# A change to a kernel

A Trainium2 kernel in raw Bass. Each change is traced through the code before it is run; then its result is given, and at the end why.

## The inputs

From the reference program:

~~~python
kernel_name = 'mk_seq_postln_d1_jaxref_r8_15bff9'
_drawn_inputs = setup_inputs
def setup_inputs(seed: int=0):
    np.random.seed(seed)
    _w = jnp.asarray
    def _L0_attn_setup():
        import jax, jax.numpy as jnp
        import numpy as np
        B, S, E, H = (2, 256, 128, 16)
        D = E // H
        key = jax.random.key(seed)
        k1, k2, k3 = jax.random.split(key, 3)
        x = jax.random.normal(k1, (B, S, E), dtype=jnp.float32)
        lim_qkv = np.sqrt(6.0 / (E + 3 * E)).astype(np.float32)
        lim_out = np.sqrt(6.0 / (E + E)).astype(np.float32)
        w_qkv = jax.random.uniform(k2, (E, 3 * E), jnp.float32, -lim_qkv, lim_qkv)
        w_out = jax.random.uniform(k3, (E, E), jnp.float32, -lim_out, lim_out)
        return {'x': x, 'w_qkv': w_qkv, 'w_out': w_out}
    _L0_attn_in = _L0_attn_setup()
    def _L0_ffn_setup():
        import jax, jax.numpy as jnp
        import numpy as np
        B, S = (4, 256)
        D_MODEL, D_FF, N_EXPERTS, TOP_K = (128, 512, 8, 2)
        T = B * S
        CAPACITY_FACTOR, MIN_CAP = (1.25, 4)
        CAP = max(int(CAPACITY_FACTOR * (T * TOP_K / N_EXPERTS)), MIN_CAP)
        key = jax.random.key(seed)
        ks = jax.random.split(key, 6)
        def w(k, shape, fan):
            return jax.random.normal(k, shape, jnp.float32) * fan ** (-0.5)
        return {'x': jax.random.normal(ks[0], (B, S, D_MODEL), jnp.float32), 'Wr': w(ks[1], (D_MODEL, N_EXPERTS), D_MODEL), 'W1': w(ks[2], (N_EXPERTS, D_MODEL, D_FF), D_MODEL), 'b1': jnp.zeros((N_EXPERTS, D_FF), jnp.float32), 'W2': w(ks[3], (N_EXPERTS, D_FF, D_MODEL), D_FF), 'b2': jnp.zeros((N_EXPERTS, D_MODEL), jnp.float32), 'fw1': w(ks[4], (D_MODEL, D_FF), D_MODEL), 'fb1': jnp.zeros((D_FF,), jnp.float32), 'fw2': w(ks[5], (D_FF, D_MODEL), D_FF), 'fb2': jnp.zeros((D_MODEL,), jnp.float32)}
    _L0_ffn_in = _L0_ffn_setup()
    _d = {'L0_attn_x': _L0_attn_in['x'], 'L0_attn_w_qkv': _L0_attn_in['w_qkv'], 'L0_attn_w_out': _L0_attn_in['w_out'], 'L0_ffn_Wr': _L0_ffn_in['Wr'], 'L0_ffn_W1': _L0_ffn_in['W1'], 'L0_ffn_b1': _L0_ffn_in['b1'], 'L0_ffn_W2': _L0_ffn_in['W2'], 'L0_ffn_b2': _L0_ffn_in['b2'], 'L0_ffn_fw1': _L0_ffn_in['fw1'], 'L0_ffn_fb1': _L0_ffn_in['fb1'], 'L0_ffn_fw2': _L0_ffn_in['fw2'], 'L0_ffn_fb2': _L0_ffn_in['fb2']}
    _x0 = _d['L0_attn_x']
    _d['L0_attn_x'] = jax.random.normal(jax.random.fold_in(jax.random.key(seed), 1), (16, 512, 128), dtype=_x0.dtype)
    del _x0
    return _d
def setup_inputs(seed=0):
    import zlib
    import numpy as np
    out = dict(_drawn_inputs(seed))
    spreads = {'L0_ffn_b1': (0.0, 0.46),
     'L0_ffn_b2': (0.0, 0.316),
     'L0_ffn_fb1': (0.0, 0.1),
     'L0_ffn_fb2': (0.0, 0.1)}
    factors = {}
    for name, (base, spread) in spreads.items():
        noise = np.random.default_rng([zlib.crc32(name.encode()), seed]).standard_normal(out[name].shape)
        drawn = base * np.exp(spread * noise) if base else spread * noise
        out[name] = jnp.asarray(drawn.astype(out[name].dtype))
    for name, factor in factors.items():
        out[name] = (out[name] * factor).astype(out[name].dtype)
    return out
~~~

## The kernel

This version passes the check below. Parts that the changes do not touch are left out, as marked.

~~~python
from contextlib import ExitStack
import concourse.bass as bass
from concourse import mybir
F32 = mybir.dt.float32
BF16 = mybir.dt.bfloat16
U32 = mybir.dt.uint32
ALU = mybir.AluOpType
ACT = mybir.ActivationFunctionType
AX = mybir.AxisListType
P = 128
BATCH, S, E = 16, 512, 128
H = 16
D = E // H
ST = S // P
SCALE = 1.0 / float(D) ** 0.5
PARTS = 3
QK_ROWS = PARTS * PARTS * D
RG = P // 2
TAIL = QK_ROWS - RG
PAIRS = H // 2
HALF = H // 2
HP = PAIRS // 2
GROUP = 4
NG = H // GROUP
VW = 32
LEAD = 12
DRAIN = H - LEAD
BANKS = 3
RING_BANKS = 4
SPARE_BANK = RING_BANKS - 1
TILES_B = H * ST
FIRST = 1
SOON = HP // 2
UNITS = NG * ST
EPS = 1e-5
TWO_ONES = 1.0 + 0x3F80 / 2.0 ** 23
def attention(nc, ctx, block, x_dram, wqkv_dram, wout_dram, xT_dram, ident, ident_dram, z, moments, rstd, attn_last, w_r, early_loads, choice_rows, zero):
    def sb(name, shape, dt):
        return ctx.enter_context(nc.sbuf_tensor(name, shape, dt))
    def ps(name, shape):
        return ctx.enter_context(nc.psum_tensor(name, shape, F32))
    def sem(name):
        return ctx.enter_context(nc.semaphore(name))
    rows_dram = nc.dram_tensor("qk_rows", [2, 2, PARTS, PARTS, D, H, S], BF16, kind="Internal").ap()
    w_qkv = sb("w_qkv", [P, 3 * E], F32)
    w_out = sb("w_out", [P, E], F32)
    xT = [sb(f"xT{i}", [P, S], F32) for i in range(2)]
    part = [sb(f"part{i}", [P, PARTS, S], BF16) for i in range(2)]
    whole = [sb(f"whole{i}", [P, S], F32) for i in range(2)]
    rest_ = [sb(f"rest{i}", [P, S], F32) for i in range(2)]
    q_main = [sb(f"q_main{i}", [P, PAIRS, S], BF16) for i in range(2)]
    k_main = [sb(f"k_main{i}", [P, PAIRS, S], BF16) for i in range(2)]
    q_tail = [sb(f"q_tail{i}", [P, PAIRS, S], BF16) for i in range(2)]
# ... lines 54 to 56 left out
    max_part = [sb(f"max_part{i}", [HALF * ST, PARTS, P], BF16) for i in range(2)]
# ... lines 58 to 68 left out
    outT = sb("outT", [P, S], F32)
# ... lines 70 to 87 left out
    misc_rd = sem("misc_rd")
# ... lines 89 to 99 left out
    mpart3 = sem("mpart3")
    mrow_in = [sem("mrow_in0"), sem("mrow_in1")]
    stats_done = sem("stats_done")
    aggr_done = sem("aggr_done")
    moments_kept = sem("moments_kept")
    z_staged = sem("z_staged")
    z_kept = sem("z_kept")
    inv_done = sem("inv_done")
    w_r_zero = sem("w_r_zero")
    early_in = sem("early_in")
    minus_half_set = sem("minus_half_set")
    zero_set = sem("zero_set")
    choice_zeroed = sem("choice_zeroed")
    rstd_done = sem("rstd_done")
    x_tok = x_dram.rearrange("b (t p) e -> b p t e", p=P)
    AT = {"norm1": 2, "outT": 3, "max1": 4, "proj": 6, "q": 7, "k": 9, "norm0": 10, "max0": 12, "v": 14}
    STATS, AGGREGATE = AT["k"], AT["v"]
    TASK = {u: task for task, u in AT.items()}
    PRO = 6
    PER_BATCH = len(AT)
    def by_half(b):
        return v_ones[b][:, :, :, :].rearrange("p t (q s j) w -> p (t q) s j w", s=2, j=GROUP)
    def maxima_for(b, c, u):
        if u < H - LEAD:
            return b, c, (u + LEAD) // 2
        if b < BATCH - 1:
            return b + 1, 1 - c, (u - (H - LEAD)) // 2
        return None
    def rows_of(parity):
        return slice(RG * parity, RG * parity + RG)
    def parity_of(slot):
        return FIRST if slot == 0 else 1 - FIRST
    RING = []
    for u in range(UNITS):
        n = GROUP * u
        task = [("misc", u)] if u in TASK else []
# ... lines 136 to 139 left out
    def exp_bank(b, n):
        return ring_ps[:, (len(RING) * b + exp_place[n]) % RING_BANKS, :]
    def task_bank(b, u):
        return ring_ps[:, (len(RING) * b + task_place[u]) % RING_BANKS, :]
    def first_bank(n):
        return ring_ps[:, (SPARE_BANK - n) % RING_BANKS, :]
    spare_bank = ring_ps[:, SPARE_BANK, :]
    def last_in_bank(b, place):
        place -= RING_BANKS
        while b > 0 or place >= 0:
            of = b if place >= 0 else b - 1
            kind, i = RING[place % len(RING)]
            if kind == "exp" or has(TASK[i], of):
                return kind, of, i
            place -= RING_BANKS
        return None, 0, 0
    def before_bank(n):
        return n - BANKS + 1 if n >= BANKS else n - (TILES_B - 1) % BANKS if n == 0 else n - BANKS
    def has(task, b):
        if task in ("norm1", "outT", "proj"):
            return b > 0
        if task in ("q", "k"):
            return b < BATCH - 2
        if task in ("max0", "v"):
            return b < BATCH - 1
        return True
    def tasks_before(b, u):
        n = sum(1 for v in TASK if v < u and has(TASK[v], b))
        if b >= 1:
            late = 2 if b == BATCH - 1 else 0
            return PRO + PER_BATCH * b - 3 - late + n
        return PRO + n
    def batches(body):
        for b in range(BATCH):
            body(b, b % 2)
    end = tasks_before(BATCH - 1, UNITS)
    def parts_to_dram(eng, b, c, qk):
        eng.wait_ge(parts_done, 2 * b + qk + 1)
        by_copy = rows_dram[c, qk].rearrange("n m d h s -> m (d h) n s" if qk == 0 else "m n d h s -> m (d h) n s")
        for copy in range(PARTS):
            eng.dma_start(by_copy[copy], part[qk][:, :, :]).then_inc(parts_out, 16)
    def first_load(eng, qk):
        eng.wait_ge(parts_out, 32 * PARTS)
        main = (q_main[0], k_main[0])[qk]
        src = rows_dram[0, qk].rearrange("n m d h s -> (n m d) h s")
        for parity in range(2):
            eng.dma_start(main[rows_of(parity), 0:SOON, :], src[0:RG, parity * HP:parity * HP + SOON, :]).then_inc(first_in, 16)
    def rest_load(eng):
        for qk, main in enumerate((q_main[0], k_main[0])):
            src = rows_dram[0, qk].rearrange("n m d h s -> (n m d) h s")
            for parity in range(2):
                eng.dma_start(main[rows_of(parity), SOON:HP, :], src[0:RG, parity * HP + SOON:parity * HP + HP, :]
                              ).then_inc(stack_in[0][0], 16)
        eng.wait_ge(tails_set, 2)
        for qk, tail in enumerate((q_tail[0], k_tail[0])):
            src = rows_dram[0, qk].rearrange("n m d h s -> (n m d) h s")
            for parity in range(2):
                eng.dma_start(tail[RG * parity:RG * parity + TAIL, 0:HP, :], src[RG:QK_ROWS, parity * HP:(parity + 1) * HP, :]
                              ).then_inc(stack_in[0][0], 16)
    def stack_load(eng, b, c, half, qks):
        eng.wait_ge(parts_out, 32 * PARTS * (b + 1))
        for qk in qks:
            main, tail = ((q_main[c], q_tail[c]), (k_main[c], k_tail[c]))[qk]
            src = rows_dram[c, qk].rearrange("n m d h s -> (n m d) h s")
            for parity in range(2):
                hs = slice(half * HALF + parity * HP, half * HALF + (parity + 1) * HP)
                ps_ = slice(half * HP, (half + 1) * HP)
                eng.dma_start(main[rows_of(parity), ps_, :], src[0:RG, hs, :]).then_inc(stack_in[c][half], 16)
                eng.dma_start(tail[RG * parity:RG * parity + TAIL, ps_, :], src[RG:QK_ROWS, hs, :]
                              ).then_inc(stack_in[c][half], 16)
    @block.sync
    def _(sp):
        sp.dma_start(xT[0][:, :], xT_dram[0]).then_inc(first_x, 16)
        sp.dma_start(ident[:, :], ident_dram).then_inc(load_ident, 16)
        sp.dma_start(w_out[:, :], wout_dram).then_inc(load_out, 16)
        def rows(b, c, half):
            sp.wait_ge(mpart3, 2 * b + half + 1)
            for parity in range(2):
                for n in range(PARTS):
                    row = RG * parity + TAIL + n
                    sp.dma_start(q_tail[c][row:row + 1, half * HP:(half + 1) * HP, :],
                                 max_part[half][HP * ST * parity:HP * ST * (parity + 1), n, :]).then_inc(mrow_in[half], 16)
        parts_to_dram(sp, 0, 0, 0)
        first_load(sp, 0)
        sp.wait_ge(first_in, 64)
        rest_load(sp)
        sp.wait_ge(stack_in[0][0], 128)
        stack_load(sp, 0, 0, 1, (0, 1))
        for qk in (0, 1):
            parts_to_dram(sp, 1, 1, qk)
        sp.wait_ge(tails_set, 4)
        stack_load(sp, 1, 1, 0, (0, 1))
        stack_load(sp, 1, 1, 1, (0, 1))
        rows(0, 0, 0)
        sp.wait_ge(w_r_zero, 1)
        for dst, src in early_loads:
            sp.dma_start(dst, src).then_inc(early_in, 16)
        def body(b, c):
            sp.dma_start(z[:, b * ST:(b + 1) * ST, 0:E], x_tok[b]).then_inc(load_z[c], 16)
            rows(b, c, 1)
            if b == 0:
                sp.wait_ge(zero_set, 1)
            each = 2 * TILES // BATCH
            sp.dma_start(choice_rows[:, b * each:(b + 1) * each, :], zero[:, :].unsqueeze(1).to_broadcast([P, each, E])
                         ).then_inc(choice_zeroed, 16)
            if b < BATCH - 2:
                for qk in (0, 1):
                    parts_to_dram(sp, b + 2, c, qk)
            if b < BATCH - 1:
                rows(b + 1, 1 - c, 0)
            if b < BATCH - 2:
                sp.wait_ge(scores_b, TILES_B * b + TILES_B // 2)
                stack_load(sp, b + 2, c, 0, (0, 1))
                sp.wait_ge(scores_b, TILES_B * b + TILES_B)
                stack_load(sp, b + 2, c, 1, (0, 1))
# ... lines 255 to 259 left out
    def _(pool):
# ... lines 261 to 271 left out
        def rest(b, qk):
            nc.gpsimd.tensor_tensor(rest_[qk][:, :], whole[qk][:, :], part[qk][:, 0, :], ALU.subtract).then_inc(rest_done, 1)
        def part3(b, qk):
            pool.wait_ge(part2_done, 2 * b + qk + 1)
            nc.gpsimd.tensor_tensor(part[qk][:, 2, :], rest_[qk][:, :], part[qk][:, 1, :],
                                    ALU.subtract).then_inc(parts_done, 1)
        def split(b, qk):
            pool.wait_ge(misc_rd, tasks_before(b - 2, AT["q" if qk == 0 else "k"]) + 1)
            pool.wait_ge(parts_out, 32 * PARTS * b)
            pool.wait_ge(parts_done, 2 * (b - 1) + qk + 1)
            nc.gpsimd.tensor_copy(part[qk][:, 0, :], whole[qk][:, :]).then_inc(part1_done, 1)
            pool.wait_ge(part1_done, 2 * (b - 2) + qk + 1)
            rest(b, qk)
            pool.wait_ge(rest_done, 2 * b + qk + 1)
            nc.gpsimd.tensor_copy(part[qk][:, 1, :], rest_[qk][:, :]).then_inc(part2_done, 1)
            part3(b, qk)
        def root(b):
            ts = slice(b * ST, (b + 1) * ST)
            if b == 0:
                pool.wait_ge(minus_half_set, 1)
            pool.wait_ge(moments_kept, b + 1)
            nc.gpsimd.tensor_tensor(rstd[:, ts], moments[:, ts, 1], minus_half[:, :], ALU.pow).then_inc(rstd_done, 1)
        def sum_z(b, c):
            pool.wait_ge(load_z[c], 8 * (b - c) + 16)
            pool.wait_ge(misc_rd, tasks_before(b + 1, AT["proj"]) + 1)
            if b >= 1:
                pool.wait_ge(stats_done, b)
            zb = z[:, b * ST:(b + 1) * ST, 0:E]
            nc.gpsimd.tensor_tensor(z_stage[:, :, :], zb, attn_out[:, :, :], ALU.add).then_inc(z_staged, 1)
            pool.wait_ge(z_staged, b + 1)
            nc.gpsimd.tensor_tensor(zb, zb, attn_out[:, :, :], ALU.add).then_inc(z_kept, 1)
        pool.wait_ge(parts_done, 2)
        for qk in (0, 1):
            pool.wait_ge(misc_rd, 3 + qk + 1)
            rest(1, qk)
        for qk in (0, 1):
            part3(1, qk)
        def body(b, c):
            if b < BATCH - 2:
                pool.wait_ge(misc_wr, 3 if b == 0 else tasks_before(b - 1, AT["v"]) + 1)
                pool.dma_start(xT[c][:, :], xT_dram[b + 2]).then_inc(load_x[c], 16)
            if b > 0:
                sum_z(b - 1, 1 - c)
            for qk in (0, 1):
                if b < BATCH - 2:
                    split(b + 2, qk)
            if b > 0:
                root(b - 1)
        batches(body)
    @block.tensor
    def _(pe):
        def claim(b, place):
            kind, of, i = last_in_bank(b, place)
            if kind == "exp":
                pe.wait_ge(exp_done, TILES_B * of + i + 1)
            elif kind == "misc":
                pe.wait_ge(misc_rd, tasks_before(of, i) + 1)
            else:
                pe.wait_ge(misc_rd, PRO)
        def t_qk(b, c, bank, qk):
            if b == 0:
                pe.wait_ge(first_x, 16)
            else:
                pe.wait_ge(load_x[c], 8 * (b + c))
            nc.tensor.matmul(bank, w_qkv[:, qk * E:(qk + 1) * E], xT[c][:, :],
                             start=True, stop=True).then_inc(misc_wr, 1)
        def t_v(c, bank):
            for t in range(ST):
                last = nc.tensor.matmul(bank[:, t * P:(t + 1) * P], xT[c][:, t * P:(t + 1) * P],
                                        w_qkv[:, 2 * E:3 * E], start=True, stop=True)
            last.then_inc(misc_wr, 1)
        def t_max(b, half, bank):
            pe.wait_ge(max_done, 64 * b + 32 * half + 32)
            nc.tensor.transpose(bank[0:HALF * ST, 0:P], neg_max[half][:, :, :, :].rearrange("p a q t -> p (a q t)"),
                                ident[:, :]).then_inc(misc_wr, 1)
        def t_norm(b, half, bank):
            pe.wait_ge(raw_done, 2 * b + half + 1)
            for t in range(ST):
                last = nc.tensor.transpose(bank[:, t * P:(t + 1) * P], out_raw[half][:, t * P:(t + 1) * P],
                                           ident[:, :])
            last.then_inc(misc_wr, 1)
        def t_outT(c, bank):
            for t in range(ST):
                last = nc.tensor.transpose(bank[:, t * P:(t + 1) * P],
                                           out_tok[c][:, t, :, :].rearrange("p h d -> p (h d)"), ident[:, :])
            last.then_inc(misc_wr, 1)
        def t_proj(bank):
            for t in range(ST):
                last = nc.tensor.matmul(bank[:, t * P:(t + 1) * P], outT[:, t * P:(t + 1) * P], w_out[:, :],
                                        start=True, stop=True)
            last.then_inc(misc_wr, 1)
        def stacks_ready(b, c, half):
            pe.wait_ge(stack_in[c][half], 64 * (b - c) + 128)
        def score_max(b, c, pair, t, slot):
            n = 2 * (ST * pair + t) + slot
            if b > 0 or n >= BANKS:
                pe.wait_ge(max_done, TILES_B * b + before_bank(n))
            rows = rows_of(parity_of(slot))
            nc.tensor.matmul(max_ps[:, n % BANKS, :], q_main[c][rows, pair, t * P:(t + 1) * P],
                             k_main[c][rows, pair, :], start=True, stop=True).then_inc(scores_a, 1)
        def score_exp(b, c, u, j):
            g, t = u // ST, u % ST
            n = GROUP * u + j
            claim(b, exp_place[n])
            nc.tensor.matmul(exp_bank(b, n), k_main[c][rows_of(j % 2), 2 * g + j // 2, t * P:(t + 1) * P],
                             q_main[c][rows_of(j % 2), 2 * g + j // 2, :], start=True, stop=False)
        def score_tail(b, c, u, j):
            g, t = u // ST, u % ST
            n = GROUP * u + j
            if u % (UNITS // 2) == 0 and j == 0:
                pe.wait_ge(mrow_in[u // (UNITS // 2)], 96 * b + 96)
            nc.tensor.matmul(exp_bank(b, n), k_tail[c][rows_of(j % 2), 2 * g + j // 2, t * P:(t + 1) * P],
                             q_tail[c][rows_of(j % 2), 2 * g + j // 2, :], start=False, stop=True).then_inc(scores_b, 1)
        def pv(b, v_slot, u):
            g, t = u // ST, u % ST
            pe.wait_ge(exp_done, TILES_B * b + GROUP * u + GROUP)
            if u % HALF == 0 and (b, u) != (0, 0):
                pe.wait_ge(raw_done, 2 * b + u // HALF)
            for j in range(GROUP):
                mm = nc.tensor.matmul(pv_ps[VW * j:VW * (j + 1), :], v_ones[v_slot][:, t, g * GROUP + j, :],
                                      probs[u % 2][:, j, :], start=(u % HALF == 0), stop=(u % HALF == HALF - 1))
            mm.then_inc(pv_done, 1)
        pe.wait_ge(load_qkv, 16)
        for b in (0, 1):
            for i, product in enumerate(("q", "k", "v")[:3 if b == 0 else 2]):
                n = 3 * b + i
                if n >= RING_BANKS:
                    pe.wait_ge(misc_rd, n - RING_BANKS + 1)
                if product == "v":
                    t_v(b, first_bank(n))
                else:
                    t_qk(b, b, first_bank(n), 0 if product == "q" else 1)
        pe.wait_ge(load_ident, 16)
        for pair in range(LEAD // 2):
            if pair == 0:
                pe.wait_ge(first_in, 64)
            elif pair == SOON:
                stacks_ready(0, 0, 0)
            elif pair == HP:
                stacks_ready(0, 0, 1)
            for t in range(ST):
                for slot in range(2):
                    score_max(0, 0, pair, t, slot)
            if pair == HP:
                pe.wait_ge(misc_rd, PRO - 1)
                t_max(0, 0, spare_bank)
        def chunk(b, c, u, i, ahead):
            t = u % 2 * 2 + i
            score_exp(b, c, u, 2 * i)
            if ahead is not None:
                score_max(*ahead, t, 0)
            score_tail(b, c, u, 2 * i)
            score_exp(b, c, u, 2 * i + 1)
            if ahead is not None:
                score_max(*ahead, t, 1)
            score_tail(b, c, u, 2 * i + 1)
        def side_task(b, c, u, task):
            claim(b, task_place[u])
            bank = task_bank(b, u)
            if task == "q":
                t_qk(b + 2, c, bank, 0)
            elif task == "k":
                t_qk(b + 2, c, bank, 1)
            elif task == "v":
                t_v(1 - c, bank)
            elif task == "max0":
                t_max(b + 1, 0, bank)
            elif task == "max1":
                t_max(b, 1, bank)
            elif task == "norm1":
                t_norm(b - 1, 1, bank)
            elif task == "outT":
                t_outT(1 - c, bank)
            elif task == "proj":
                if b == 1:
                    pe.wait_ge(load_out, 16)
                t_proj(bank)
            else:
                t_norm(b, 0, bank)
        def body(b, c):
            for u in range(UNITS):
                ahead = maxima_for(b, c, u)
                if ahead is not None and ahead[2] % HP == 0 and u % 2 == 0:
                    stacks_ready(ahead[0], ahead[1], ahead[2] // HP)
                task = TASK.get(u)
                task = task if task is not None and has(task, b) else ""
                chunk(b, c, u, 0, ahead)
                if task and not task.startswith("max"):
                    side_task(b, c, u, task)
                chunk(b, c, u, 1, ahead)
                if task.startswith("max"):
                    side_task(b, c, u, task)
                if u > 0:
                    pv(b, c, u - 1)
                elif b > 0:
                    pv(b - 1, 1 - c, UNITS - 1)
        batches(body)
        pv(BATCH - 1, 1, UNITS - 1)
        pe.wait_ge(misc_rd, end)
        t_norm(BATCH - 1, 1, spare_bank)
        pe.wait_ge(misc_rd, end + 1)
        t_outT(1, spare_bank)
        pe.wait_ge(misc_rd, end + 2)
        t_proj(spare_bank)
    @block.scalar
    def _(act):
        def exps(b, u, heads):
            if 0 in heads and 16 * b + u >= 2:
                act.wait_ge(pv_done, 16 * b + u - 1)
            for j in heads:
                n = GROUP * u + j
                act.wait_ge(scores_b, TILES_B * b + n + 1)
                nc.scalar.activation(probs[u % 2][:, j, :], exp_bank(b, n), ACT.Exp,
                                     scale=SCALE).then_inc(exp_done, 1)
        def e_part1(qk, count, bank):
            act.wait_ge(misc_wr, count + 1)
            nc.scalar.copy(part[qk][:, 0, :], bank)
        def e_whole(b, qk, count, bank):
            act.wait_ge(misc_wr, count + 1)
            if b >= 1:
                act.wait_ge(rest_done, 2 * (b - 1) + qk + 1)
            nc.scalar.copy(whole[qk][:, :], bank).then_inc(misc_rd, 1)
        def e_part2(b, qk):
            act.wait_ge(rest_done, 2 * b + qk + 1)
            nc.scalar.copy(part[qk][:, 1, :], rest_[qk][:, :]).then_inc(part2_done, 1)
        def e_v(c, count, bank):
            act.wait_ge(misc_wr, count + 1)
            split = bank.rearrange("p (a s j d) -> p a s j d", s=2, j=GROUP, d=D)
            for sub in range(2):
                last = nc.scalar.copy(by_half(c)[:, :, sub, :, sub * (D + 1):sub * (D + 1) + D], split[:, :, sub, :, :])
            last.then_inc(misc_rd, 1)
        def e_max(b, half, count, bank):
            act.wait_ge(misc_wr, count + 1)
            if b >= 1:
                act.wait_ge(mrow_in[half], 96 * b)
            nc.scalar.copy(max_part[half][:, 0, :], bank[0:HALF * ST, 0:P]).then_inc(mpart1, 1)
        def e_outT(count, bank):
            act.wait_ge(misc_wr, count + 1)
            nc.scalar.copy(outT[:, :], bank).then_inc(misc_rd, 1)
        def e_z(b, count, bank):
            act.wait_ge(misc_wr, count + 1)
            if b >= 1:
                act.wait_ge(z_kept, b)
            nc.scalar.copy(attn_out[:, :, :], bank.rearrange("p (t e) -> p t e", t=ST)).then_inc(misc_rd, 1)
        def e_raw(b, half, count):
            act.wait_ge(pv_done, UNITS * b + HALF * half + HALF)
            act.wait_ge(misc_wr, count)
            nc.scalar.copy(out_raw[half][:, :], pv_ps[:, :]).then_inc(raw_done, 1)
# ... lines 520 to 524 left out
        act.wait_ge(v_ones_set, 2)
        act.wait_ge(misc_rd, 2)
        e_v(0, 2, first_bank(2))
        first_load(act, 1)
        act.wait_ge(parts_out, 32 * PARTS)
        for qk in (0, 1):
            e_part1(qk, 3 + qk, first_bank(3 + qk))
# ... lines 532 to 551 left out
        def body(b, c):
            for u in range(UNITS):
                task = TASK.get(u)
                task = task if task is not None and has(task, b) else ""
                exps(b, u, (0, 1))
                if task and not task.startswith("max"):
                    side_copy(b, c, u, task)
                exps(b, u, (2, 3))
                if task.startswith("max"):
                    side_copy(b, c, u, task)
                if u == HALF:
                    e_raw(b, 0, tasks_before(b, 0))
                elif u == 0 and b > 0:
                    e_raw(b - 1, 1, tasks_before(b, 0))
# ... lines 566 to 571 left out
    def _(dve):
        def maximum(b, pair, t, slot):
            n = 2 * (ST * pair + t) + slot
            dve.wait_ge(scores_a, TILES_B * b + n + 1)
            if pair % HP == 0 and t == 0 and slot == 0 and b >= 1:
                dve.wait_ge(mpart1, 2 * b - 1 + pair // HP)
            nc.vector.tensor_reduce(neg_max[pair // HP][:, parity_of(slot), pair % HP, t:t + 1], max_ps[:, n % BANKS, :],
                                    AX.X, ALU.max, negate=True).then_inc(max_done, 1)
        def max_rest1(b, half, bank):
            n = 2 * b + half
            dve.wait_ge(mpart1, n + 1)
            nc.vector.tensor_tensor(max_rest[half][:, 0, :], bank[0:HALF * ST, 0:P], max_part[half][:, 0, :], ALU.subtract
                                    ).then_inc(misc_rd, 1)
        def max_part2(b, half, count):
            dve.wait_ge(misc_rd, count + 1)
            nc.vector.tensor_copy(max_part[half][:, 1, :], max_rest[half][:, 0, :]).then_inc(mpart2, 1)
        def max_part3(b, half):
            dve.wait_ge(mpart2, 2 * b + half + 1)
            nc.vector.tensor_tensor(max_part[half][:, 2, :], max_rest[half][:, 0, :], max_part[half][:, 1, :], ALU.subtract
                                    ).then_inc(mpart3, 1)
        def by_head(bank):
            return bank.rearrange("p (t j w) -> p t j w", t=ST, w=VW)[:, :, :, 0:2 * (D + 1)].rearrange(
                "p t j (s x) -> p t j s x", x=D + 1)
        def invert(count, bank):
            dve.wait_ge(misc_wr, count + 1)
            nc.vector.reciprocal(inv_den[:, :, :, :], by_head(bank)[:, :, :, :, D]).then_inc(inv_done, 1)
        def normalise(b, c, half, bank):
            dve.wait_ge(inv_done, 2 * b + half + 1)
            heads = out_tok[c][:, :, half * HALF:(half + 1) * HALF, :].rearrange("p t (s j) d -> p t j s d", s=2)
            for sub in range(2):
                last = nc.vector.tensor_tensor(heads[:, :, :, sub, :], by_head(bank)[:, :, :, sub, 0:D],
                                               inv_den[:, :, :, sub].unsqueeze(3).to_broadcast([P, ST, GROUP, D]), ALU.mult)
            last.then_inc(misc_rd, 1)
        def stats(b, t):
            if t == 0:
                dve.wait_ge(z_staged, b + 1)
            last = nc.vector.bn_stats(tile_stats[:, t, :], z_stage[:, t, :])
            if t == ST - 1:
                last.then_inc(stats_done, 1)
        def aggregate(t):
            last = nc.vector.bn_aggr(tile_moments[:, t, :], tile_stats[:, t, :])
            if t == ST - 1:
                last.then_inc(aggr_done, 1)
        def first_norm(b):
            dve.wait_ge(rstd_done, b + 1)
            dve.wait_ge(z_kept, b + 1)
            for t in range(b * ST, (b + 1) * ST):
                nc.vector.tensor_scalar(z[:, t, 0:E], z[:, t, 0:E], moments[:, t, 0:1], rstd[:, t:t + 1], ALU.subtract, ALU.mult)
        def keep_moments(b):
            dve.wait_ge(aggr_done, b + 1)
            nc.vector.tensor_tensor(moments[:, b * ST:(b + 1) * ST, :], tile_moments[:, :, :], eps_col[:, :, :],
                                    ALU.add).then_inc(moments_kept, 1)
        def tails(b):
            nc.vector.memset(q_tail[b][:, :, :], 0.0).then_inc(tails_set, 1)
            nc.vector.memset(k_tail[b][:, :, :].rearrange("p a s -> p (a s)").bitcast(F32), TWO_ONES).then_inc(tails_set, 1)
        def first_split(qk):
            dve.wait_ge(first_part1, qk + 1)
            nc.vector.tensor_tensor(rest_[qk][:, :], first_bank(qk), part[qk][:, 0, :], ALU.subtract).then_inc(rest_done, 1)
            dve.wait_ge(rest_done, qk + 1)
            dve.sem_inc(misc_rd, 1)
            nc.vector.tensor_copy(part[qk][:, 1, :], rest_[qk][:, :]).then_inc(part2_done, 1)
            dve.wait_ge(part2_done, qk + 1)
            nc.vector.tensor_tensor(part[qk][:, 2, :], rest_[qk][:, :], part[qk][:, 1, :], ALU.subtract
                                    ).then_inc(parts_done, 1)
        tails(0)
        for qk in (0, 1):
            first_split(qk)
        tails(1)
        nc.vector.memset(eps_col[:, :, 0:1], 0.0)
        nc.vector.memset(eps_col[:, :, 1:2], EPS)
        for pair in range(LEAD // 2):
            for n in range(2 * ST):
                maximum(0, pair, n // 2, n % 2)
            if pair == HP:
                max_rest1(0, 0, spare_bank)
                max_part2(0, 0, PRO - 1)
                max_part3(0, 0)
        def body(b, c):
            for u in range(UNITS):
                count = tasks_before(b, u)
                task, before = TASK.get(u), TASK.get(u - 1)
                task = task if task is not None and has(task, b) else ""
                before = before if before is not None and has(before, b) else ""
                done = b > 0
                if u == AGGREGATE and done:
                    dve.wait_ge(stats_done, b)
                ahead = maxima_for(b, c, u)
                for t in range(ST):
                    if ahead is not None:
                        maximum(ahead[0], ahead[2], u % 2 * 2 + t // 2, t % 2)
                    if task.startswith("norm"):
                        if t == 1:
                            invert(count, task_bank(b, u))
                        elif t == 2 and task == "norm1":
                            normalise(b - 1, 1 - c, 1, task_bank(b, u))
                        elif t == 2:
                            normalise(b, c, 0, task_bank(b, u))
                    if before.startswith("max") and t < 2:
                        mb, half = (b + 1, 0) if before == "max0" else (b, 1)
                        if t == 0:
                            max_part2(mb, half, tasks_before(b, u - 1))
                        else:
                            max_part3(mb, half)
                    if u == STATS and done:
                        stats(b - 1, t)
                    if u == AGGREGATE and done:
                        aggregate(t)
                if u == AGGREGATE and done:
                    keep_moments(b - 1)
                if b == BATCH - 1 and u >= DRAIN:
                    first_norm(u - DRAIN)
                    if u >= UNITS - 2:
                        first_norm(u - DRAIN + 2)
                if task == "max0":
                    max_rest1(b + 1, 0, task_bank(b, u))
                elif task == "max1":
                    max_rest1(b, 1, task_bank(b, u))
        batches(body)
        invert(end, spare_bank)
        normalise(BATCH - 1, 1, 1, spare_bank)
        first_norm(BATCH - 2)
TILES = BATCH * S // P
CHUNKS = BATCH
WAYS = 4
GROUPS = CHUNKS // WAYS
TOK = BATCH * S
FF, EXP, CAP = 512, 8, 320
FC = FF // P
ET = -(-CAP // P)
SLOT_TILES = EXP * CAP // P
def pieces_of(e):
    pieces, slot = [], e * CAP
    while slot < (e + 1) * CAP:
        rows = min(P - slot % P, (e + 1) * CAP - slot)
        pieces.append((slot // P, slot % P, rows, slot - e * CAP))
        slot += rows
    return pieces
def last_expert(tile):
    return (tile * P + P - 1) // CAP
ONE_HOT = 16
NHOT = 2 * TILES // ONE_HOT
NV = 2
ROW = E + EXP
EARLY = 8
LATE = CHUNKS - EARLY
PIECES = 2 * FC
RANK_AT = [2, 4, 6, 8, 10, 12, 14, 16]
HOT_AT = [26, 29, 32, 35, 38, 41, 44, 47]
AHEAD = 15
SINGLE = 2
BESIDE = 12
PAIRED = (CHUNKS - SINGLE) // 2
ROOTS = [(2 * j, 2 * j + 2) for j in range(PAIRED)] + [(k, k + 1) for k in range(2 * PAIRED, CHUNKS)]
RING_LOADS = 4
STORE_LAG = 10
SUM_ROWS = 2 * TOK + SLOT_TILES * P
NORM_TILES = ST // 2
def feed_forward(nc, ctx, block, w, ident, z, moments, rstd, attn_last, w_r, fw1, fb1, sum_rows, out_dram):
    def sb(name, shape, dt=F32):
        return ctx.enter_context(nc.sbuf_tensor(name, shape, dt))
    def ps(name, shape):
        return ctx.enter_context(nc.psum_tensor(name, shape, F32))
    def sem(name):
        return ctx.enter_context(nc.semaphore(name))
    x1_rows = nc.dram_tensor("x1_rows", [TOK, ROW], F32, kind="Internal").ap()
# ... lines 737 to 764 left out
    before = [sb(f"before{i}", [P, TILES], BF16) for i in range(2)]
# ... lines 766 to 797 left out
    def rank_bank(e):
        return (rank_ps, tr_ps)[e % 2][:, 0:TILES]
# ... lines 800 to 840 left out
    def place(k):
        return k if k < EARLY else k + EXP
# ... lines 843 to 845 left out
    N_FB, N_CONST, N_EXP = 2 * 16, 6 * 16, 4 * 16
    def tiles_of(k):
        return slice(k * ST, (k + 1) * ST)
    def loaded(k, c):
        return x1T[:, 2 * (k % RING_LOADS) + c, :].rearrange("p (t e) -> p t e", t=ST)
# ... lines 851 to 881 left out
    def _(pool):
# ... lines 883 to 887 left out
        def gather(t):
            pool.indirect_dma_start(out=gathered[:, t, :], out_offset=None, in_=x1_rows,
                                    in_offset=bass.IndirectOffsetOnAxis(ap=from_row[:, t:t + 1], axis=0)
                                    ).then_inc(gather_in[t], 16)
        def scatter(t):
            pool.wait_ge(weighed, last_expert(t) + 1)
            pool.indirect_dma_start(out=sum_rows, out_offset=bass.IndirectOffsetOnAxis(ap=to_row[:, t:t + 1], axis=0),
                                    in_=gathered[:, t, 0:E], in_offset=None).then_inc(scatter_out, 16)
        pool.wait_ge(rows_done, 1)
        pool.wait_ge(x1_out, 16 * CHUNKS)
# ... lines 898 to 903 left out
        def root(j):
            first, end = ROOTS[j]
            ts = slice(first * ST, end * ST)
            pool.wait_ge(aggr2_done, j + 1)
            nc.gpsimd.tensor_tensor(rstd[:, ts], moments[:, ts, 1], minus_half[:, 0:(end - first) * ST], ALU.pow).then_inc(rstd2_done, 1)
        def normalise(k, j):
            pool.wait_ge(shift2_done, j + 1)
            for tile in range(k * ST + NORM_TILES, (k + 1) * ST):
                last = nc.gpsimd.tensor_scalar(result[:, tile, :], z[:, tile, 0:E], rstd[:, tile:tile + 1],
                                               shift2[:, tile:tile + 1], ALU.mult, ALU.add)
            last.then_inc(out_ready2, 1)
# ... lines 915 to 922 left out
        def chunk_T(k):
            pe.wait_ge(x1_ready, k + 1)
            if k > 1:
                pe.wait_ge(tr_rd, k - 1)
            for t in range(ST):
                mm = nc.tensor.transpose(tr_x[k % 2][:, t * P:(t + 1) * P], z[:, k * ST + t, 0:E], ident[:, :])
            mm.then_inc(tr_wr, 1)
        def router(g):
            pe.wait_ge(tr_rd, g * WAYS + WAYS)
            for j in range(WAYS):
                mm = nc.tensor.matmul(logit_ps[VW * j:VW * (j + 1), :], w_r[:, :], x1T[:, g * WAYS + j, :],
                                      start=True, stop=True)
            mm.then_inc(lt_wr, 1)
        def back(g):
            pe.wait_ge(lt_kept, g + 1)
            if g > 0:
                pe.wait_ge(lg_kept, g)
            for t in range(ST):
                mm = nc.tensor.transpose(rank_ps[:, t * P:(t + 1) * P], logitT[:, t * P:(t + 1) * P], ident[:, :])
            mm.then_inc(lg_wr, 1)
        def ranks(e):
            pe.wait_ge(elig_done, e + 1)
            nc.tensor.matmul(rank_bank(e), upto_less[:, :], elig[e % 2][:, :], start=True, stop=False)
            nc.tensor.matmul(rank_bank(e), ones[:, :], before[e % 2][:, :], start=False, stop=True).then_inc(rank_wr, 1)
        def hots(n):
            pe.wait_ge(hot_done, n + 1)
            for j in range(ONE_HOT):
                mm = nc.tensor.matmul(hot_ps, one_lo[n % 2][:, j, :], one_hi[n % 2][:, j, :, :].rearrange("p v t -> p (v t)"),
                                      start=(n == 0 and j == 0), stop=(n == NHOT - 1 and j == ONE_HOT - 1))
            mm.then_inc(hot_used, 1)
        def layer1(k, f):
            if k > 0:
                pe.wait_ge(h_rd, FC * (place(k) - 1) + f + 1)
            nc.tensor.matmul(h_ps[:, f, :], fw1[:, f * P:(f + 1) * P], x1T[:, k, :], start=True, stop=True).then_inc(h_wr, 1)
# ... lines 957 to 999 left out
        def rows_T(e):
            for tile, _, _, _ in pieces_of(e):
                pe.wait_ge(gather_in[tile], 16)
            if e >= 2:
                pe.wait_ge(tr_rd, CHUNKS + e - 1)
            for tile, first, n, at in pieces_of(e):
                rows = slice(first, first + n)
                mm = nc.tensor.transpose(tr_e[e % 2][:, at:at + n], gathered[rows, tile, 0:E], ident[rows, rows])
            mm.then_inc(tr_wr, 1)
        def expert2(e):
            pe.wait_ge(h_rd, FC * (EARLY + e) + FC)
            if e >= 2:
                pe.wait_ge(weighed, e - 1)
            elif e == 0:
                pe.wait_ge(y_rd, EARLY)
            for t, (_, first, n, at) in enumerate(pieces_of(e)):
                for f in range(FC):
                    mm = nc.tensor.matmul(y_e[e % 2][first:first + n, t * P:(t + 1) * P],
                                          hidden[(EARLY + e) % 2][:, f, at:at + n], w2[:, e, f, :],
                                          start=(f == 0), stop=(f == FC - 1))
            mm.then_inc(y_wr, 1)
# ... lines 1021 to 1044 left out
        def keep_x1T(k):
            act.wait_ge(tr_wr, k + 1)
            nc.scalar.copy(x1T[:, k, :], tr_x[k % 2][:, :]).then_inc(tr_rd, 1)
        def keep_router(g):
            act.wait_ge(lt_wr, g + 1)
            nc.scalar.copy(logitT[:, :], logit_ps[:, :]).then_inc(lt_kept, 1)
        def keep_logits(g):
            act.wait_ge(lg_wr, g + 1)
            nc.scalar.copy(logits[:, g * WAYS * ST:(g + 1) * WAYS * ST, :].rearrange("p (j t) e -> p t j e", t=ST),
                           rank_ps[:, :].rearrange("p (t j x) -> p t j x", t=ST, x=VW)[:, :, :, 0:EXP]).then_inc(lg_kept, 1)
        def gelus(at, width, bias, tiles=range(FC)):
            for f in tiles:
                act.wait_ge(h_wr, FC * at + f + 1)
                if f == 0 and at >= 2:
                    act.wait_ge(y_wr, at - 1)
                nc.scalar.activation(hidden[at % 2][:, f, 0:width], h_ps[:, f, 0:width], ACT.Gelu,
                                     bias=bias[:, f:f + 1]).then_inc(h_rd, 1)
        def keep_y(k):
            act.wait_ge(y_wr, place(k) + 1)
            if k < EARLY:
                nc.scalar.copy(y_fb[:, tiles_of(k), :], y_ps[:, :].rearrange("p (t e) -> p t e", t=ST)).then_inc(y_rd, 1)
                return
            act.wait_ge(over_done, 1)
            for t in range(ST):
                tile = k * ST + t
                ins = nc.scalar.activation(y_fb[:, tile, :], y_e[(k - EARLY) % 2][:, t * P:(t + 1) * P], ACT.Identity,
                                           scale=over[:, tile:tile + 1])
            ins.then_inc(y_rd, 1)
# ... lines 1073 to 1090 left out
        def keep_T(e):
            act.wait_ge(tr_wr, CHUNKS + e + 1)
            if e >= 2:
                act.wait_ge(h_wr, FC * (EARLY + e - 2) + FC)
            nc.scalar.copy(gatheredT[:, e % 2, :, :].rearrange("p t e -> p (t e)")[:, 0:CAP],
                           tr_e[e % 2][:, 0:CAP]).then_inc(tr_rd, 1)
# ... lines 1097 to 1103 left out
        def normalise(k):
            act.wait_ge(shift2_done, root_of[k] + 1)
            for tile in range(k * ST, k * ST + NORM_TILES):
                last = nc.scalar.activation(result[:, tile, :], z[:, tile, 0:E], ACT.Identity,
                                            scale=rstd[:, tile:tile + 1], bias=shift2[:, tile:tile + 1])
            last.then_inc(out_ready, 1)
# ... lines 1110 to 1120 left out
    def _(dve):
        done = [0]
        def step(ins):
            done[0] += 1
            ins.then_inc(v, 1)
            dve.wait_ge(v, done[0])
        def each(col, tiles=TILES):
            return col.unsqueeze(2).to_broadcast([P, tiles, EXP])
# ... lines 1129 to 1137 left out
        step(ins)
        vec.tensor_scalar(moments[:, last, 1], moments[:, last, 1], EPS, None, ALU.add).then_inc(last_eps, 1)
        dve.wait_ge(ld_const, N_CONST)
        vec.tensor_scalar(upto_less[:, :], upto_f[:, :], -1.0, None, ALU.add)
# ... lines 1142 to 1171 left out
        def slots_of(e):
            step(vec.tensor_tensor(keep[:, :], elig[e % 2][:, :], over_e[:, :], ALU.subtract))
            vec.scalar_tensor_tensor(slot_of[:, :, e], rank_bank(e), float(e * CAP), keep[:, :], ALU.add, ALU.mult)
# ... lines 1175 to 1239 left out
        def add_over(k, addend):
            for tile in range(k * ST, (k + 1) * ST):
                ins = vec.scalar_tensor_tensor(z[:, tile, 0:E], addend(tile), over[:, tile:tile + 1], z[:, tile, 0:E],
                                               ALU.mult, ALU.add)
            return ins
        def early_y(k):
            dve.wait_ge(y_rd, k + 1)
            yb = y_fb[:, tiles_of(k), :]
            step(vec.tensor_tensor(yb, yb, fb2[:, :].unsqueeze(1).to_broadcast([P, ST, E]), ALU.add))
            add_over(k, lambda tile: y_fb[:, tile, :])
        def late_bias(k):
            return add_over(k, lambda tile: fb2[:, :])
# ... lines 1252 to 1270 left out
        def add_choices(k):
            dve.wait_ge(sum_load[k % RING_LOADS], 32 * (k // RING_LOADS + 1))
            zb = z[:, tiles_of(k), 0:E]
            step(vec.tensor_tensor(zb, zb, loaded(k, 0), ALU.add))
            vec.tensor_tensor(zb, zb, loaded(k, 1), ALU.add).then_inc(sums_added, 1)
            dve.wait_ge(sums_added, k + 1)
            if k >= EARLY:
                dve.wait_ge(y_rd, k + 1)
                step(vec.tensor_tensor(zb, zb, y_fb[:, tiles_of(k), :], ALU.add))
        def statistics(first, end):
            for k in range(first, end):
                add_choices(k)
                for tile in range(k * ST, (k + 1) * ST):
                    ins = vec.bn_stats(stats2[:, tile, :], z[:, tile, 0:E])
            step(ins)
            for tile in range(first * ST, end * ST):
                ins = vec.bn_aggr(moments[:, tile, :], stats2[:, tile, :])
            step(ins)
            ts = slice(first * ST, end * ST)
            vec.tensor_scalar(moments[:, ts, 1], moments[:, ts, 1], EPS, None, ALU.add).then_inc(aggr2_done, 1)
        def scale_and_shift(j):
            ts = slice(ROOTS[j][0] * ST, ROOTS[j][1] * ST)
            dve.wait_ge(rstd2_done, j + 1)
            vec.scalar_tensor_tensor(shift2[:, ts], moments[:, ts, 0], -1.0, rstd[:, ts], ALU.mult, ALU.mult
                                     ).then_inc(shift2_done, 1)
# ... lines 1296 to 1300 left out
def program(nc, x, w_qkv, w_out, w, out):
    sum_rows = nc.dram_tensor("sum_rows", [SUM_ROWS, E], F32, kind="Internal").ap()
    choice_rows = sum_rows[0:2 * TOK, :].rearrange("(p r) e -> p r e", p=P)
    with (nc.sbuf_tensor("z", [P, TILES, ROW], F32) as z, nc.sbuf_tensor("moments", [P, TILES, 2], F32) as moments,
          nc.sbuf_tensor("rstd", [P, TILES], F32) as rstd, nc.sbuf_tensor("attn_last", [P, ST, E], F32) as attn_last,
          nc.sbuf_tensor("ident", [P, P], F32) as ident, nc.sbuf_tensor("zero_row", [P, E], F32) as zero,
          nc.sbuf_tensor("w_r", [P, VW], F32) as w_r,
          nc.sbuf_tensor("fw1_sb", [P, FF], F32) as fw1, nc.sbuf_tensor("fb1_sb", [P, FC], F32) as fb1):
# ... lines 1309 to 1317 left out
_INPUTS = ["L0_attn_x", "L0_attn_w_qkv", "L0_attn_w_out", "L0_ffn_Wr", "L0_ffn_W1", "L0_ffn_W2", "L0_ffn_fw1",
           "L0_ffn_fw2", "L0_ffn_fb2"]
def kernel(**inputs):
# ... lines 1321 to 1334 left out
    arrays["order"] = np.tile(np.arange(EXP, 0, -1, dtype=np.float32), (P, 1))
    arrays["slot_lo"] = np.tile(np.arange(P, dtype=np.float32), (P, 1))
    arrays["slot_hi"] = np.tile(np.arange(1, SLOT_TILES + 1, dtype=np.float32), (P, 1))
# ... lines 1338 to 1344 left out
    aps = {name: nc.dram_tensor("in_" + name, a.shape, mybir.dt.from_np(a.dtype), kind="ExternalInput").ap()
           for name, a in arrays.items()}
    out = nc.dram_tensor("out_0", (BATCH, S, E), F32, kind="ExternalOutput").ap()
# ... lines 1348 to 1352 left out
~~~

## The check

Each version is built for the chip and then run in the instruction-level simulator with its race detector on. The run must end, and the outputs must be finite and agree with the reference within bounds. A version can fail by a data race, a semaphore race, a deadlock, NaN or inf, wrong values, a read of memory that it has not written, or a refusal by the build. The simulator fills memory that was never written with NaN and refuses most reads of bytes that still belong to an earlier tile.

## Change 1, to the kernel above

~~~diff
--- before.py
+++ after.py
@@ -23,7 +23,7 @@
 GROUP = 4
 NG = H // GROUP
 VW = 32
-LEAD = 12
+LEAD = 11
 DRAIN = H - LEAD
 BANKS = 3
 RING_BANKS = 4
@@ -112,7 +112,7 @@
     choice_zeroed = sem("choice_zeroed")
     rstd_done = sem("rstd_done")
     x_tok = x_dram.rearrange("b (t p) e -> b p t e", p=P)
-    AT = {"norm1": 2, "outT": 3, "max1": 4, "proj": 6, "q": 7, "k": 9, "norm0": 10, "max0": 12, "v": 14}
+    AT = {"norm1": 2, "outT": 3, "max1": 5, "proj": 6, "q": 7, "k": 9, "max0": 13, "v": 14, "norm0": 15}
     STATS, AGGREGATE = AT["k"], AT["v"]
     TASK = {u: task for task, u in AT.items()}
     PRO = 6
@@ -121,9 +121,9 @@
         return v_ones[b][:, :, :, :].rearrange("p t (q s j) w -> p (t q) s j w", s=2, j=GROUP)
     def maxima_for(b, c, u):
         if u < H - LEAD:
-            return b, c, (u + LEAD) // 2
+            return b, c, (u + LEAD) // 2, (u + LEAD) % 2 * 2
         if b < BATCH - 1:
-            return b + 1, 1 - c, (u - (H - LEAD)) // 2
+            return b + 1, 1 - c, (u + LEAD - H) // 2, (u + LEAD - H) % 2 * 2
         return None
     def rows_of(parity):
         return slice(RG * parity, RG * parity + RG)
@@ -214,11 +214,10 @@
         sp.dma_start(w_out[:, :], wout_dram).then_inc(load_out, 16)
         def rows(b, c, half):
             sp.wait_ge(mpart3, 2 * b + half + 1)
-            for parity in range(2):
-                for n in range(PARTS):
-                    row = RG * parity + TAIL + n
-                    sp.dma_start(q_tail[c][row:row + 1, half * HP:(half + 1) * HP, :],
-                                 max_part[half][HP * ST * parity:HP * ST * (parity + 1), n, :]).then_inc(mrow_in[half], 16)
+            for n in range(PARTS):
+                row = TAIL + n
+                sp.dma_start(q_tail[c][row:row + RG + 1:RG, half * HP:(half + 1) * HP, :],
+                             max_part[half][:, n, :]).then_inc(mrow_in[half], 16)
         parts_to_dram(sp, 0, 0, 0)
         first_load(sp, 0)
         sp.wait_ge(first_in, 64)
@@ -228,9 +227,9 @@
         for qk in (0, 1):
             parts_to_dram(sp, 1, 1, qk)
         sp.wait_ge(tails_set, 4)
+        rows(0, 0, 0)
         stack_load(sp, 1, 1, 0, (0, 1))
         stack_load(sp, 1, 1, 1, (0, 1))
-        rows(0, 0, 0)
         sp.wait_ge(w_r_zero, 1)
         for dst, src in early_loads:
             sp.dma_start(dst, src).then_inc(early_in, 16)
@@ -379,7 +378,7 @@
             g, t = u // ST, u % ST
             n = GROUP * u + j
             if u % (UNITS // 2) == 0 and j == 0:
-                pe.wait_ge(mrow_in[u // (UNITS // 2)], 96 * b + 96)
+                pe.wait_ge(mrow_in[u // (UNITS // 2)], 48 * b + 48)
             nc.tensor.matmul(exp_bank(b, n), k_tail[c][rows_of(j % 2), 2 * g + j // 2, t * P:(t + 1) * P],
                              q_tail[c][rows_of(j % 2), 2 * g + j // 2, :], start=False, stop=True).then_inc(scores_b, 1)
         def pv(b, v_slot, u):
@@ -402,28 +401,27 @@
                 else:
                     t_qk(b, b, first_bank(n), 0 if product == "q" else 1)
         pe.wait_ge(load_ident, 16)
-        for pair in range(LEAD // 2):
-            if pair == 0:
+        for m in range(LEAD):
+            if m == 0:
                 pe.wait_ge(first_in, 64)
-            elif pair == SOON:
+            elif m == 2 * SOON:
                 stacks_ready(0, 0, 0)
-            elif pair == HP:
+            elif m == 2 * HP:
                 stacks_ready(0, 0, 1)
-            for t in range(ST):
+            for i in range(2):
                 for slot in range(2):
-                    score_max(0, 0, pair, t, slot)
-            if pair == HP:
-                pe.wait_ge(misc_rd, PRO - 1)
-                t_max(0, 0, spare_bank)
+                    score_max(0, 0, m // 2, m % 2 * 2 + i, slot)
+                if m == 2 * HP and i == 0:
+                    pe.wait_ge(misc_rd, PRO - 1)
+                    t_max(0, 0, spare_bank)
         def chunk(b, c, u, i, ahead):
-            t = u % 2 * 2 + i
             score_exp(b, c, u, 2 * i)
             if ahead is not None:
-                score_max(*ahead, t, 0)
+                score_max(*ahead[0:3], ahead[3] + i, 0)
             score_tail(b, c, u, 2 * i)
             score_exp(b, c, u, 2 * i + 1)
             if ahead is not None:
-                score_max(*ahead, t, 1)
+                score_max(*ahead[0:3], ahead[3] + i, 1)
             score_tail(b, c, u, 2 * i + 1)
         def side_task(b, c, u, task):
             claim(b, task_place[u])
@@ -451,7 +449,7 @@
         def body(b, c):
             for u in range(UNITS):
                 ahead = maxima_for(b, c, u)
-                if ahead is not None and ahead[2] % HP == 0 and u % 2 == 0:
+                if ahead is not None and ahead[2] % HP == 0 and ahead[3] == 0:
                     stacks_ready(ahead[0], ahead[1], ahead[2] // HP)
                 task = TASK.get(u)
                 task = task if task is not None and has(task, b) else ""
@@ -503,7 +501,7 @@
         def e_max(b, half, count, bank):
             act.wait_ge(misc_wr, count + 1)
             if b >= 1:
-                act.wait_ge(mrow_in[half], 96 * b)
+                act.wait_ge(mrow_in[half], 48 * b)
             nc.scalar.copy(max_part[half][:, 0, :], bank[0:HALF * ST, 0:P]).then_inc(mpart1, 1)
         def e_outT(count, bank):
             act.wait_ge(misc_wr, count + 1)
@@ -639,12 +637,14 @@
         tails(1)
         nc.vector.memset(eps_col[:, :, 0:1], 0.0)
         nc.vector.memset(eps_col[:, :, 1:2], EPS)
-        for pair in range(LEAD // 2):
-            for n in range(2 * ST):
-                maximum(0, pair, n // 2, n % 2)
-            if pair == HP:
-                max_rest1(0, 0, spare_bank)
-                max_part2(0, 0, PRO - 1)
+        for m in range(LEAD):
+            for n in range(4):
+                maximum(0, m // 2, m % 2 * 2 + n // 2, n % 2)
+                if m == 2 * HP and n == 2:
+                    max_rest1(0, 0, spare_bank)
+                elif m == 2 * HP and n == 3:
+                    max_part2(0, 0, PRO - 1)
+            if m == 2 * HP:
                 max_part3(0, 0)
         def body(b, c):
             for u in range(UNITS):
@@ -658,7 +658,7 @@
                 ahead = maxima_for(b, c, u)
                 for t in range(ST):
                     if ahead is not None:
-                        maximum(ahead[0], ahead[2], u % 2 * 2 + t // 2, t % 2)
+                        maximum(ahead[0], ahead[2], ahead[3] + t // 2, t % 2)
                     if task.startswith("norm"):
                         if t == 1:
                             invert(count, task_bank(b, u))
@@ -680,8 +680,8 @@
                     keep_moments(b - 1)
                 if b == BATCH - 1 and u >= DRAIN:
                     first_norm(u - DRAIN)
-                    if u >= UNITS - 2:
-                        first_norm(u - DRAIN + 2)
+                    if u >= UNITS - 3:
+                        first_norm(u - 2)
                 if task == "max0":
                     max_rest1(b + 1, 0, task_bank(b, u))
                 elif task == "max1":
~~~

### Trace

1. The hunks in order.
- `LEAD` 12→11, so `DRAIN` is 5.
- `AT`: max1 4→5, norm0 10→15, max0 12→13. Ring places and `misc_wr`/`misc_rd` counts follow.
- `maxima_for` returns a fourth item, the first t.
- `rows` sends 3 DMAs instead of 6, each with a partition step of 64, into `q_tail`; `mrow_in` is touched.
- `rows(0, 0, 0)` moves ahead of the batch 1 stack loads.
- `score_tail` and `e_max` count 48 instead of 96.
- The prologue runs by half pairs on PE and DVE; `t_max(0, 0)` and its split go inside m = 8.
- `chunk`, the `stacks_ready` test and the DVE `maximum` use `ahead[3]`.
- `first_norm` at the drain uses `u >= UNITS - 3` and `u - 2`.

2. Maxima coverage. With m = 2·pair + (t ≥ 2), the prologue does m = 0..10. Units 0..4 do m = 11..15: u=0 gives pair 5, t from 2; u=4 gives pair 7, t from 2. Units 5..15 do m = 0..10 of the next batch. Sixteen halves in all, each once. The score number n = 8·pair + 2t + slot equals 4m + 2i + slot, so `scores_a` and `max_done` stay in issue order.

3. `stacks_ready`: pair % 4 == 0 with `ahead[3] == 0` happens at m = 0 (u=5) and m = 8 (u=13). In the prologue m = 4 and 8 stand for pairs 2 and 4. Every half is waited for before its first read.

4. Are the maxima complete for the transposes? max1 at the end of u=5 needs 64b+64, and u=4 completes it. max0 at the end of u=13 needs 64(b+1)+32; m = 7 falls at u=12. Both hold. `neg_max` reuse: at u=5 `maximum` waits mpart1 ≥ 2(b+1)−1 = 2b+1, which is `e_max(b, 0)`; at u=13 it waits 2b+2, which is `e_max(b, 1)` from u=5. Closed by the `mpart1` wait.

5. Row DMAs. D = 8, `QK_ROWS` = 72, `TAIL` = 8. The slice 8+n : 73+n : 64 gives rows 8+n and 72+n, the same two as before. The destination is 2·4·512 = 4096 elements and the source 32·128 = 4096. The source rows run parity-major by `"p a q t -> p (a q t)"`. The step is in dim 0, where the Trainium skill's DMA page wants partition steps. Three DMAs give 48, matching `48 * b + 48` and `48 * b`.

6. Does moving `rows(0, 0, 0)` block sync for ever? It waits mpart3 ≥ 1. That needs m = 8, hence `stack_in[0][1]`, which sync issued earlier. On PE, at m = 8, n = 32 and 33 are issued, then `t_max` waits max_done 32; DVE has reached that. DVE does n = 34 before `max_rest1`; PE's score 34 follows `t_max` and needs only max_done 32. No cycle appears there.

7. The drain. u = 5..15 gives `first_norm` 0..10; u = 13, 14, 15 add 11, 12, 13; the end does 14. All once. `root(13)` is issued in pool body 14, so the wait can be met.

8. norm0 at 15. `t_norm(b, 0)` waits raw_done 2b+1, produced at u=8. `out_raw[0]` is next overwritten at u=8 of the next batch behind misc_wr ≥ `tasks_before(b, 0)`, which counts this task. `inv_done` order stays norm1(b−1), norm0(b). `spare_bank` at the end is behind misc_rd ≥ `end`, which includes norm0.

9. The shared counter `misc_rd`. ACT increments it for q, k, v, outT and proj; DVE increments it in `max_rest1` and `normalise`, and in the prologue's `first_split` for batch 0's q and k. A wait for `tasks_before(b, u) + 1` names a particular task only if increments come in task order. The question is what holds that order between max0 (u=13, DVE) and v (u=14, ACT), now in adjacent units.

10. DVE at u=13 runs four `maximum` calls, n = 32..35, and only then `max_rest1(b + 1, 0, ...)` with `.then_inc(misc_rd, 1)`. ACT at u=13 does `e_max` (which increments mpart1), then `exps(14, (0, 1))`, then v's side copy. `e_v` waits for misc_wr, that is for `t_v` on PE.

11. What does PE need before `t_v`? `chunk(b, c, 14, 0)` with m = 9 issues scores n = 36 and 37. The latter waits max_done ≥ 64(b+1) + 35, so the maxima through n = 34. DVE's n = 35 and `max_rest1` come later in its queue, so this does not order them.

12. What of the bank claims? PE issues max0 after its unit's four exps, and v after two. The exact ring lines are partly left out; read in that issue order, max0 is at place p, exps 14.0 and 14.1 at p+1 and p+2, v at p+3. v claims place p−1, exp 13.3, which gives an `exp_done` wait. The first claim of max0's own bank is exp 14.2 at p+4, issued after `t_v`. So `t_v`, and then `e_v`, can finish while `max_rest1` is still queued.

13. The older spacing: max0 at 12 put exp 13.3 at p+4, before v at 14. PE had then already waited for `max_rest1`. Similarly k at 9 and norm0 at 10 are both mid-unit, and exp 10.1 at distance 4 claims k first. The order came from distance; the new distance 3 loses it.

14. max1 at 5 and proj at 6 form the same pair for b > 0. Score n = 5 of m = 1 waits only max_done 64(b+1) + 3, while `max_rest1` follows the fourth maximum of u=5. `e_z` waits misc_wr and z_kept, and z_kept is older work. There is no order here either.

15. Consequence for b = 0. Let T = `tasks_before(0, 13)`. PE's claim for exp 14.2 waits misc_rd ≥ T+1, and so does `max_part2` with `count + 1`. Either `max_rest1` or `e_v` can supply that increment. If `e_v` supplies it, PE may overwrite the bank that `max_rest1` still reads, and `max_part2` may read `max_rest[0]` without its wait covering the write. The VectorE page of the Trainium skill says that a same-engine read after write is not safe without a wait. `side_copy` is left out and unchanged; a hidden wait there on DVE's progress could restore the order, but no printed line does.

16. v at 14 and norm0 at 15 are both mid-unit: exp 15.1 is four places after v and claims it, so that pair stays ordered.

17. Weighing. Coverage, counts, DMA shapes and the drain close. The open fault is `misc_rd`, incremented by two engines with nothing printed ordering the two increments, first at u=13/14 of batch 0, later at u=5/6. A bank overwrite is its possible consequence; the ambiguous wait exists on every schedule. The forecast is a semaphore race, with a data race as the next candidate.

Verdict before the run: it fails with a semaphore race (chance of passing: 23 in 100).

### Result

The version failed with a semaphore race.

~~~text
SemaphoreRace: Activation (I-8419) increments semaphore 117:misc_rd from 10 to 11 and is not ordered after DVE (I-11212)'s wait for it >= 10, which can be met by DVE (I-11208) (incremented it to 10) and also by this update: on hardware the wait may pass after either.
~~~

## Trying a fix

Steps 9 to 15 name it: in batch 0 `max_rest1` (I-11208) makes 10, `max_part2` waits for it (I-11212), and `e_v` (I-8419) makes 11. `e_v` must follow the counted increment; `e_z` has step 14's same slip after max1.

~~~diff
--- before.py
+++ after.py
@@ -494,4 +494,5 @@
             nc.scalar.copy(part[qk][:, 1, :], rest_[qk][:, :]).then_inc(part2_done, 1)
         def e_v(c, count, bank):
+            act.wait_ge(misc_rd, count)
             act.wait_ge(misc_wr, count + 1)
             split = bank.rearrange("p (a s j d) -> p a s j d", s=2, j=GROUP, d=D)
@@ -508,4 +509,5 @@
             nc.scalar.copy(outT[:, :], bank).then_inc(misc_rd, 1)
         def e_z(b, count, bank):
+            act.wait_ge(misc_rd, count)
             act.wait_ge(misc_wr, count + 1)
             if b >= 1:
~~~

Each new wait puts the ACT increment after every earlier task's, so `max_part2` and the PE claims name one task again. `max_rest1` needs only older scores and `e_max`, which ACT has already passed, so no cycle appears. The prologue's count of 2 matches its printed wait. The left-out callers likely pass `tasks_before` counts; a second fault hidden in the regrouped row DMAs or the moved norm0 remains the main risk. Chance of passing: 82 in 100.

The patched version passed the check.

The pass confirms that ordering `e_v` behind `max_rest1` removes the reported race; nothing was run on a chip. The wait in `e_z` was not tested alone, and the message does not name that pair. The patch cures the fault and keeps the new `AT` units. It gives up letting the two Activation copies run ahead of `max_rest1`. The counts passed to both are partly a reading of left-out callers.

## Why change 1 failed

For a wait for at least a count, an increment that it did not count is safe when ordered after the wait, or after the increments that the wait counted. The kernel before the change had the first by printed lines: with max0 at 12 and v at 14, PE issues score n = 41 before `t_v`, which needs the maxima through n = 38, and DVE issues that one after `max_part2`'s wait. The patch supplies the second.

Chip, not run: after max0 a `maximum` stands between `max_rest1` and `max_part2`, and the VectorE page of the Trainium skill measured one intervening op as removing the stale read. PE's claim for exp 14.2 could pass early and overwrite a bank still being read, but that placement rests on left-out `RING` lines, so harm there is unclear. After max1 in batch 15 no maxima are left to stand between the two, so an `e_z` that ran early could let `max_part2` read stale values.

The trace in hindsight. The forecast was right, and the trace had found the cause. Steps 9 to 12 decided it: two incrementing engines, and PE needing maxima only through n = 34.

Step 13 credits the bank claim with the old order. That would be enough, since an increment may also follow the ones that the wait counted, but it rests on left-out `RING` lines; the order through `max_done` can be read from printed ones. Step 15 leaves out the `maximum` between the two DVE instructions.

Steps 12, 13 and 16 rest on left-out `RING` lines, and step 15 allows for a hidden wait in the left-out `side_copy`. The first result settles that doubt for max0 and v. It does not name max1 and proj of step 14; the patched version orders that pair too, untested alone.

To carry over. When tasks counted on one semaphore by two engines move closer together, check for each wait that every increment that it does not count is ordered after that wait, or after the increments that it counted, by waits such as the one on `max_done` here.
